# A change to a kernel

A Trainium2 kernel in Tile for eight cores. Each change is traced through the code before it is run; then its result is given, and at the end why.

## The reference

~~~python
import numpy as np
import jax
import jax.numpy as jnp
def _softmax(x, axis=-1):
    return jax.nn.softmax(x, axis=axis)
def _gelu(x):
    return jax.nn.gelu(x, approximate=True)
def _silu(x):
    return jax.nn.silu(x)
def _sigmoid(x):
    return jax.nn.sigmoid(x)
def _layernorm(x, axis=-1, eps=1e-05):
    m = jnp.mean(x, axis=axis, keepdims=True)
    v = jnp.var(x, axis=axis, keepdims=True)
    return (x - m) / jnp.sqrt(v + eps)
def _scatter_add(tgt, idx, src, axis=0):
    return tgt.at[idx].add(src)
def _segment_sum(src, seg, n):
    return jax.ops.segment_sum(src, seg, n)
kernel_name = 'mk_seq_preln_d1_jaxref_r8_932339'
def setup_float32(seed: int=0):
    np.random.seed(seed)
    _w = jnp.asarray
    def _L0_attn_setup():
        import jax, jax.numpy as jnp
        import numpy as np
        B, N, D_IN, D_OUT = (4, 256, 128, 128)
        key = jax.random.key(0)
        k = jax.random.split(key, 6)
        x = jax.random.normal(k[0], (B, N, D_IN), dtype=jnp.float32)
        sc_in = 1.0 / np.sqrt(D_IN)
        sc_out = 1.0 / np.sqrt(D_OUT)
        W_spin = jax.random.uniform(k[1], (D_OUT, D_IN), jnp.float32, -sc_in, sc_in)
        b_spin = jax.random.uniform(k[2], (D_OUT,), jnp.float32, -sc_in, sc_in)
        W_global = jax.random.uniform(k[3], (D_OUT, D_OUT), jnp.float32, -sc_out, sc_out)
        W_J = jax.random.uniform(k[4], (D_OUT, D_OUT), jnp.float32, -sc_out, sc_out)
        beta = jnp.ones((1,), dtype=jnp.float32)
        return {'x': x, 'W_spin': W_spin, 'b_spin': b_spin, 'W_global': W_global, 'W_J': W_J, 'beta': beta}
    _L0_attn_in = _L0_attn_setup()
    def _L0_ffn_setup():
        import jax, jax.numpy as jnp
        import numpy as np
        E, K, D, H = (8, 2, 128, 256)
        B, S = (1, 128)
        def _grouped_swiglu(x_sorted, counts, w1, w2, w3):
            if hasattr(jax.lax, 'ragged_dot'):
                gs = counts.astype(jnp.int32)
                h = jax.nn.silu(jax.lax.ragged_dot(x_sorted, w1, gs)) * jax.lax.ragged_dot(x_sorted, w3, gs)
                return jax.lax.ragged_dot(h, w2, gs)
            pos = jnp.arange(x_sorted.shape[0])
            eid = jnp.searchsorted(jnp.cumsum(counts), pos, side='right')
            out = jnp.zeros((x_sorted.shape[0], w2.shape[-1]), x_sorted.dtype)
            for e in range(w1.shape[0]):
                xm = jnp.where((eid == e)[:, None], x_sorted, 0.0)
                he = jax.nn.silu(xm @ w1[e]) * (xm @ w3[e])
                out = out + he @ w2[e]
            return out
        key = jax.random.key(0)
        k0, k1, k2, k3, k4 = jax.random.split(key, 5)
        sD = 1.0 / np.sqrt(D)
        sH = 1.0 / np.sqrt(H)
        return {'hidden_states': jax.random.normal(k0, (B, S, D), jnp.float32), 'gate_w': jax.random.normal(k1, (E, D), jnp.float32) * sD, 'w1': jax.random.normal(k2, (E, D, H), jnp.float32) * sD, 'w2': jax.random.normal(k3, (E, H, D), jnp.float32) * sH, 'w3': jax.random.normal(k4, (E, D, H), jnp.float32) * sD}
    _L0_ffn_in = _L0_ffn_setup()
    _d = {'L0_attn_x': _L0_attn_in['x'], 'L0_attn_W_spin': _L0_attn_in['W_spin'], 'L0_attn_b_spin': _L0_attn_in['b_spin'], 'L0_attn_W_global': _L0_attn_in['W_global'], 'L0_attn_W_J': _L0_attn_in['W_J'], 'L0_attn_beta': _L0_attn_in['beta'], 'L0_ffn_gate_w': _L0_ffn_in['gate_w'], 'L0_ffn_w1': _L0_ffn_in['w1'], 'L0_ffn_w2': _L0_ffn_in['w2'], 'L0_ffn_w3': _L0_ffn_in['w3']}
    _x0 = _d['L0_attn_x']
    _d['L0_attn_x'] = jax.random.normal(jax.random.fold_in(jax.random.key(0), 1), (2, 1024, 128), dtype=_x0.dtype)
    del _x0
    return _d
def reference_float32(L0_attn_x, L0_attn_W_spin, L0_attn_b_spin, L0_attn_W_global, L0_attn_W_J, L0_attn_beta, L0_ffn_gate_w, L0_ffn_w1, L0_ffn_w2, L0_ffn_w3):
    def _L0_attn_ref(x, W_spin, b_spin, W_global, W_J, beta):
        import jax, jax.numpy as jnp
        import numpy as np
        B, N, D_IN, D_OUT = (4, 256, 128, 128)
        s = jnp.einsum('bni,oi->bno', x, W_spin) + b_spin
        mean_field = jnp.mean(s, axis=1, keepdims=True)
        global_influence = jnp.einsum('bmd,od->bmo', mean_field, W_global)
        energy_fields = jnp.einsum('bnd,od->bno', s, W_J)
        scale = 1.0 / jnp.sqrt(jnp.float32(s.shape[2]))
        scores = jnp.einsum('bnd,bmd->bnm', energy_fields, s) * scale
        affinities = jax.nn.softmax(scores, axis=-1)
        local_field = jnp.einsum('bnm,bmd->bnd', affinities, s)
        return jnp.tanh(beta * (s + global_influence + local_field))
    def _L0_ffn_ref(hidden_states, gate_w, w1, w2, w3):
        import jax, jax.numpy as jnp
        import numpy as np
        E, K, D, H = (8, 2, 128, 256)
        B, S = (1, 128)
        def _grouped_swiglu(x_sorted, counts, w1, w2, w3):
            if hasattr(jax.lax, 'ragged_dot'):
                gs = counts.astype(jnp.int32)
                h = jax.nn.silu(jax.lax.ragged_dot(x_sorted, w1, gs)) * jax.lax.ragged_dot(x_sorted, w3, gs)
                return jax.lax.ragged_dot(h, w2, gs)
            pos = jnp.arange(x_sorted.shape[0])
            eid = jnp.searchsorted(jnp.cumsum(counts), pos, side='right')
            out = jnp.zeros((x_sorted.shape[0], w2.shape[-1]), x_sorted.dtype)
            for e in range(w1.shape[0]):
                xm = jnp.where((eid == e)[:, None], x_sorted, 0.0)
                he = jax.nn.silu(xm @ w1[e]) * (xm @ w3[e])
                out = out + he @ w2[e]
            return out
        x = hidden_states.reshape(-1, D)
        N = x.shape[0]
        scores = jax.nn.softmax(x @ gate_w.T, axis=-1)
        top_scores, sel = jax.lax.top_k(scores, K)
        sel_flat = sel.T.reshape(-1)
        scores_flat = top_scores.T.reshape(-1)
        order = jnp.argsort(sel_flat, stable=True)
        tok_sorted = order % N
        scores_sorted = scores_flat[order]
        counts = jnp.bincount(sel_flat, length=E)
        x_sorted = x[tok_sorted]
        y = _grouped_swiglu(x_sorted, counts, w1, w2, w3)
        weighted = y * scores_sorted[:, None]
        out = jnp.zeros((N, D), x.dtype).at[tok_sorted].add(weighted)
        return out.reshape(hidden_states.shape)
    x = L0_attn_x
    x = x + _L0_attn_ref(_layernorm(x, axis=-1), L0_attn_W_spin, L0_attn_b_spin, L0_attn_W_global, L0_attn_W_J, L0_attn_beta)
    x = x + _L0_ffn_ref(_layernorm(x, axis=-1), L0_ffn_gate_w, L0_ffn_w1, L0_ffn_w2, L0_ffn_w3)
    return x
_drawn_inputs = setup_float32
def setup_float32(seed=0):
    import zlib
    import numpy as np
    out = dict(_drawn_inputs(seed))
    spreads = {}
    factors = {'L0_attn_W_J': 3.144}
    for name, (base, spread) in spreads.items():
        noise = np.random.default_rng([zlib.crc32(name.encode()), seed]).standard_normal(out[name].shape)
        drawn = base * np.exp(spread * noise) if base else spread * noise
        out[name] = jnp.asarray(drawn.astype(out[name].dtype))
    for name, factor in factors.items():
        out[name] = (out[name] * factor).astype(out[name].dtype)
    return out
def setup_inputs():
    return {k: jnp.asarray(v).astype(jnp.bfloat16) for k, v in setup_float32(0).items()}
def reference(**inputs):
    out = reference_float32(**{k: v.astype(jnp.float32) for k, v in inputs.items()})
    return jax.tree.map(lambda v: v.astype(jnp.bfloat16), out)
~~~

## The kernel

This version passes the check below.

~~~python
import math
import concourse.bass as bass
from concourse import mybir
from concourse.libnrt import PhysicalAddress, get_dma_mask_from_physical, logical_to_physical_core_id
ACT = mybir.ActivationFunctionType
ALU = mybir.AluOpType
AX = mybir.AxisListType
ET = mybir.EngineType
BF = mybir.dt.bfloat16
F32 = mybir.dt.float32
I32 = mybir.dt.int32
GROUPS = [list(range(8))]
NK, D, NQ, E, H = 1024, 128, 256, 8, 256
EPS = 1e-5
LIM = 50.0
ORDER = """
bn0 bn1 ag0 bn3 ag1 bn2 ve0 ag3 w2624:0 Tw ag2 bn5 pw0 Bmm ve1 WT bn7 Bs bn6 pw1 ag7 w384:4 Hmm nmr0 Amb ag6 n1_ n0_
Tg ve3 bn4 Hs pw3 nmr1 ag5 betaf w128:0 F0 ag4 n3_ n2_ ve2 xT0 TT pw2 nmr3 w576:1 F1 n7_ Amm n6_ GWm SG1 xT1 AT n4_ V0
GW n5_ F3 ST00 sq sk0 F2 xT3 ST10 xT2 EX00 NR MF nm V1 EX10 ST01 mf fl ST11 sk1 EX01 SG2 PV00 sg w256:3 PV01 EX11 IF
rec0 PV10 fd0 PV11 th0 rec1 rs0 fd1 b20 th1 a20 LOAD v20 rs1 p20 b21 a21 n20 v21 w3648:0 T20 p21 x2T0 w704:0 U100 n21
L0 U300 si00 mx0 T21 U101 df0 x2T1 U102 tg0 mk0 hs00 L1 U113 dn0 rc0 U110 mx1 si01 wg0 m300 df1 U112 e10 mk1 G00 tg1
e20 si02 G01 dn1 e30 U103 gm00 si12 U111 rc1 wn0 U301 wg1 gm01 si03 D00 G10 hs01 y00 G11 gm10 U302 si10 m301 U303 gs11
m302 U311 U310 si11 gm11 D02 hs11 m303 D01 U312 hs10 y01 U313 m311 m312 D03 si13 hs13 o0 D12 m310 D11 m313 D10 e11 D13
e21 e31 o1
""".split()
BANK = dict(
    item.split("=")
    for item in """
Bp=1 Tp=0 Hp=2 Gp=4 tp0=5 tp1=6 tp2=4 tp3=2 Ap=3 ST00=5 ST01=1 ST10=6 ST11=4 nrm=3 V0=1 V1=2 gw=7 mfp=7 sgp=0 zp0=5
xp0=7 lp0=2 gb00=2 gb01=1 h100=6 h300=1 yq0=2 h101=4 h301=5 Y=4 h102=5 h302=1 h103=4 h303=5 zp1=3 xp1=0 lp1=3 gb10=0
gb11=4 h110=6 h310=0 h111=3 h311=6 h112=0 h312=1 h113=7 h313=3
""".split()
)
ON = dict(
    item.split("=")
    for item in """
gm11=ACT m300=POOL m301=POOL m310=ACT m311=POOL m313=ACT mf=DVE n0=ACT n3=ACT n6=ACT raw00=1 sg=ACT sk1=DVE xT0=DVE
xT1=DVE xT2=DVE xT3=DVE
""".split()
)
FREE_BANKS = "0123"
def input_shard_spec():
    return {"L0_attn_x": ("core_a", None, None)}
def kernel(tc, ins, outs):
    nc = tc.nc
    PE, DVE, SC, PL, SP = nc.tensor, nc.vector, nc.scalar, nc.gpsimd, nc.sync
    ENG = {"DVE": DVE, "ACT": SC, "POOL": PL}
    x = ins["L0_attn_x"][0]
    out = outs[0]
    with (
        tc.tile_pool(name="sb", bufs=1) as cp,
        tc.tile_pool(name="ps", bufs=1, space=bass.MemoryType.PSUM) as pp,
    ):
        def sb(name, shape, dt=F32):
            return cp.tile(shape, dt, name=name)
        xr = x.rearrange("(c p t) d -> c p t d", c=4, p=128)
        xo = x.rearrange("(c t p) d -> c p t d", c=4, p=128)
        xb = sb("xb", [128, 8, D], BF)
        for arm in tc.SwitchCoreId([ET.SP], n=128):
            own = arm.logical % 4
            for c in range(4):
                SP.dma_start(out=xb[:, 2 * c : 2 * c + 2, :], in_=(xr if c else xo)[(own + c) % 4])
        W = sb("W", [128, D], BF)
        Wg = sb("Wg", [128, D], BF)
        WJ = sb("WJ", [128, D], BF)
        bcol = sb("bcol", [128, 1], BF)
        beta = sb("beta", [128, 1], BF)
        gw = sb("gw", [8, D], BF)
        w1 = sb("w1", [128, E, H], BF)
        w3 = sb("w3", [128, E, H], BF)
        w2 = sb("w2", [128, E, 2, D], BF)
        SP.dma_start(out=bcol[:], in_=ins["L0_attn_b_spin"].rearrange("(p o) -> p o", o=1))
        SP.dma_start(out=Wg[:], in_=ins["L0_attn_W_global"][:, :])
        SP.dma_start(out=gw[:], in_=ins["L0_ffn_gate_w"][:, :])
        SP.dma_start(out=beta[:], in_=ins["L0_attn_beta"].rearrange("(o p) -> o p", o=1).to_broadcast([128, 1]))
        SP.dma_start(out=w1[:], in_=ins["L0_ffn_w1"].rearrange("e d h -> d e h"))
        SP.dma_start(out=w3[:], in_=ins["L0_ffn_w3"].rearrange("e d h -> d e h"))
        SP.dma_start(out=w2[:], in_=ins["L0_ffn_w2"].rearrange("e (p c) d -> p e c d", c=2))
        ones = sb("ones", [128, 512], BF)
        ident = sb("ident", [128, 128], BF)
        nident = sb("nident", [128, 128], BF)
        ident2 = sb("ident2", [128, 128], BF)
        scratch = sb("scratch", [128, 1])
        epst = sb("epst", [128, 1])
        nhalf = sb("nhalf", [128, 2])
        ybuf = nc.dram_tensor("ybuf", [8, 2, 128, D], BF)
        osb = sb("osb", [128, 2, D], BF)
        st, mv, ve, rstd, nmr = sb("st", [128, 8, 6]), sb("mv", [128, 8, 2]), sb("ve", [128, 8]), sb("rstd", [128, 8]), sb("nmr", [128, 8])
        xn = sb("xn", [128, 8, D], BF)
        xnT = sb("xnT", [128, NK], BF)
        sk = sb("sk", [128, 8, D + 1], BF)
        AT = sb("AT", [128, NQ], BF)
        sq = sb("sq", [128, NQ], BF)
        nmax = sb("nmax", [128, 1])
        flag = sb("flag", [128, 1], I32)
        Bs, Hs, WT = sb("Bs", [128, D], BF), sb("Hs", [128, D], BF), sb("WT", [128, D], BF)
        TT = sb("TT", [128, D + 8], BF)
        WgT, gwT = TT[:, 0:D], TT[:, D : D + 8]
        GW = sb("GW", [128, D], BF)
        betaf = sb("betaf", [128, 1])
        mx, mxb = sb("mx", [128, 2, 2]), sb("mxb", [128, 2], BF)
        PT = sb("PT", [128, 2, 8, 128], BF)
        mf = sb("mf", [128, 1], BF)
        sg = sb("sg", [128, 2, D])
        h, th, fld = sb("h", [128, 2, D]), sb("th", [128, 2, D]), sb("fld", [128, 2, D])
        rden = sb("rden", [128, 2])
        st2, mv2, ve2, rs2 = sb("st2", [128, 2, 6]), sb("mv2", [128, 2, 2]), sb("ve2", [128, 2]), sb("rs2", [128, 2])
        x2 = sb("x2", [128, 2, D], BF)
        x2T = sb("x2T", [128, 2, 128], BF)
        sl = sb("sl", [128, 2, 4, 4, 128], BF)
        hh = sb("hh", [128, 2, 4, 4, 128], BF)
        h3s = sb("h3s", [128, 2, 4, 4, 128], BF)
        top, df, tg, dn, ee, mk = (sb(n, [128, 2, 8]) for n in ("top", "df", "tg", "dn", "ee", "mk"))
        es = sb("es", [128, 2])
        wgt = sb("wgt", [128, 2, 8], BF)
        wgn = sb("wgn", [128, 2, 8])
        xg = sb("xg", [128, 2, E, 128], BF)
        gs = sb("gs", [128, 2, E, 128], BF)
        acc = sb("acc", [128, 2, D])
        live = {}
        def ps(name, shape=(128, 512), dt=F32):
            if name not in live:
                live[name] = pp.tile(list(shape), dt, tag=f"bank{BANK[name]}", name=name)
            return live[name]
        def evac(name, dst, src, scale=1.0):
            if ON.get(name, "ACT") == "ACT":
                SC.activation(out=dst, in_=src, func=ACT.Copy, scale=scale)
            elif scale == 1.0:
                DVE.tensor_copy(out=dst, in_=src)
            else:
                DVE.tensor_scalar(out=dst, in0=src, scalar1=scale, scalar2=None, op0=ALU.mult)
        stages = {}
        def stage(name):
            def put(fn):
                stages[name] = fn
                return fn
            return put
        def filler(cols, bank):
            wt = pp.tile([128, 512], F32, tag=f"bank{bank}", name="warm")
            while cols > 0:
                PE.matmul(wt[:, 0 : min(512, cols)], lhsT=ones[:, 0:128], rhs=ones[:, 0 : min(512, cols)], start=True, stop=True)
                cols -= 512
        def q4(ap):
            return ap.rearrange("p (f q) -> p f q", f=4)
        @stage("Bmm")
        def _():
            PE.matmul(ps("Bp")[:, 0:D], lhsT=WJ[:], rhs=W[:], start=True, stop=True)
        @stage("Bs")
        def _():
            evac("Bs", Bs[:], ps("Bp")[:, 0:D])
        @stage("Tw")
        def _():
            PE.transpose(ps("Tp", [128, D], BF)[:], W[:], ident[:])
        @stage("WT")
        def _():
            evac("WT", WT[:], ps("Tp")[:])
        @stage("Hmm")
        def _():
            PE.matmul(ps("Hp", [128, D])[:], lhsT=W[:], rhs=Bs[:], start=True, stop=True)
        @stage("Hs")
        def _():
            evac("Hs", Hs[:], ps("Hp")[:])
        @stage("Tg")
        def _():
            gp = ps("Gp", [128, D + 8], BF)
            PE.transpose(gp[:, 0:D], Wg[:], ident[:])
            PE.transpose(gp[:, D : D + 8], gw[:], ident[0:8, 0:8])
        @stage("TT")
        def _():
            evac("TT", TT[:], ps("Gp")[:])
        @stage("GWm")
        def _():
            PE.matmul(ps("gw", [128, D])[:], lhsT=W[:], rhs=WgT, start=True, stop=True)
        @stage("GW")
        def _():
            evac("GW", GW[:], ps("gw")[:])
        @stage("betaf")
        def _():
            SC.activation(out=betaf[:], in_=beta[:], func=ACT.Copy)
        def ln1(t):
            @stage(f"bn{t}")
            def _():
                DVE.bn_stats(out=st[:, t, :], in_=xb[:, t, :])
            @stage(f"ag{t}")
            def _():
                DVE.bn_aggr(out=mv[:, t, :], in_=st[:, t, :])
            @stage(f"n{t}_")
            def _():
                on = ON.get(f"n{t}", "DVE")
                if on == "ACT":
                    SC.activation(
                        out=xn[:, t, :], in_=xb[:, t, :], func=ACT.Identity, scale=rstd[:, t : t + 1],
                        bias=nmr[:, t : t + 1],
                    )
                else:
                    ENG[on].tensor_scalar(
                        out=xn[:, t, :], in0=xb[:, t, :], scalar1=mv[:, t, 0:1], scalar2=rstd[:, t : t + 1],
                        op0=ALU.subtract, op1=ALU.mult,
                    )
        def ln1_pair(c):
            s2 = slice(2 * c, 2 * c + 2)
            @stage(f"ve{c}")
            def _():
                DVE.tensor_scalar(out=ve[:, s2], in0=mv[:, s2, 1], scalar1=EPS, scalar2=None, op0=ALU.add)
            @stage(f"pw{c}")
            def _():
                PL.tensor_tensor(out=rstd[:, s2], in0=ve[:, s2], in1=nhalf[:], op=ALU.pow)
            @stage(f"nmr{c}")
            def _():
                DVE.scalar_tensor_tensor(
                    out=nmr[:, s2], in0=mv[:, s2, 0], scalar=-1.0, in1=rstd[:, s2], op0=ALU.mult, op1=ALU.mult
                )
            @stage(f"F{c}")
            def _():
                tp = ps(f"tp{c}", [128, 2 * D], BF)
                for i in range(2):
                    PE.transpose(tp[:, i * D : (i + 1) * D], xn[:, 2 * c + i, :], ident[:])
            @stage(f"xT{c}")
            def _():
                evac(f"xT{c}", xnT[:, c * 256 : (c + 1) * 256], ps(f"tp{c}")[:])
        for t in range(8):
            ln1(t)
        for c in range(4):
            ln1_pair(c)
        @stage("Amb")
        def _():
            PE.matmul(ps("Ap", [128, NQ])[:], lhsT=Bs[:], rhs=bcol[:].to_broadcast([128, NQ]), start=True, stop=False)
        @stage("Amm")
        def _():
            PE.matmul(ps("Ap")[:], lhsT=Hs[:], rhs=xnT[:, 0:NQ], start=False, stop=True)
        @stage("AT")
        def _():
            evac("AT", AT[:], ps("Ap")[:], scale=1.0 / math.sqrt(D))
        @stage("sq")
        def _():
            ENG[ON.get("sq", "DVE")].tensor_tensor(out=sq[:], in0=AT[:], in1=AT[:], op=ALU.mult)
        @stage("NR")
        def _():
            PE.matmul(ps("nrm", [128, NQ])[:], lhsT=ones[:, 0:128], rhs=sq[:], start=True, stop=True)
        @stage("nm")
        def _():
            DVE.tensor_reduce(out=nmax[:], in_=ps("nrm")[:], axis=AX.X, op=ALU.max)
        @stage("fl")
        def _():
            DVE.tensor_scalar(out=flag[:], in0=nmax[:], scalar1=LIM * LIM / D, scalar2=None, op0=ALU.is_gt)
        def scoresT(bank, t, b, stop):
            for i in range(4):
                kt = 4 * b + i
                PE.matmul(
                    bank[:, i * 128 : (i + 1) * 128], lhsT=xnT[:, kt * 128 : (kt + 1) * 128],
                    rhs=AT[:, t * 128 : (t + 1) * 128], start=(i == 0), stop=(stop and i == 3), skip_group_check=True,
                )
        def expo(bank, t, b):
            SC.activation(out=PT[:, t, 4 * b : 4 * b + 4, :], in_=q4(bank[:]), func=ACT.Exp)
        def pv(zp, t, b):
            for kt in range(4 * b, 4 * b + 4):
                PE.matmul(zp[:], lhsT=PT[:, t, kt, :], rhs=sk[:, kt, :], start=(kt == 0), stop=(kt == 7))
        def attention(t):
            for b in range(2):
                stages[f"ST{t}{b}"] = lambda t=t, b=b: scoresT(ps(f"ST{t}{b}"), t, b, True)
                stages[f"EX{t}{b}"] = lambda t=t, b=b: expo(ps(f"ST{t}{b}"), t, b)
                stages[f"PV{t}{b}"] = lambda t=t, b=b: pv(ps(f"zp{t}", [128, D + 1]), t, b)
            @stage(f"rec{t}")
            def _():
                DVE.reciprocal(out=rden[:, t : t + 1], in_=ps(f"zp{t}")[:, D : D + 1])
            @stage(f"fd{t}")
            def _():
                DVE.scalar_tensor_tensor(
                    out=fld[:, t, :], in0=ps(f"zp{t}")[:, 0:D], scalar=rden[:, t : t + 1], in1=sg[:, t, :],
                    op0=ALU.mult, op1=ALU.add,
                )
            @stage(f"th{t}")
            def _():
                SC.activation(out=th[:, t, :], in_=fld[:, t, :], func=ACT.Tanh, scale=betaf[:])
            @stage(f"rs{t}")
            def _():
                DVE.tensor_tensor(out=h[:, t, :], in0=th[:, t, :], in1=xb[:, t, :], op=ALU.add)
            @stage(f"b2{t}")
            def _():
                DVE.bn_stats(out=st2[:, t, :], in_=h[:, t, :])
            @stage(f"a2{t}")
            def _():
                DVE.bn_aggr(out=mv2[:, t, :], in_=st2[:, t, :])
            @stage(f"v2{t}")
            def _():
                DVE.tensor_scalar(out=ve2[:, t : t + 1], in0=mv2[:, t, 1:2], scalar1=EPS, scalar2=None, op0=ALU.add)
            @stage(f"p2{t}")
            def _():
                PL.tensor_tensor(out=rs2[:, t : t + 1], in0=ve2[:, t : t + 1], in1=nhalf[:, 0:1], op=ALU.pow)
            @stage(f"n2{t}")
            def _():
                DVE.tensor_scalar(
                    out=x2[:, t, :], in0=h[:, t, :], scalar1=mv2[:, t, 0:1], scalar2=rs2[:, t : t + 1],
                    op0=ALU.subtract, op1=ALU.mult,
                )
            @stage(f"T2{t}")
            def _():
                PE.transpose(ps(f"xp{t}", [128, 128], BF)[:], x2[:, t, :], ident[:])
            @stage(f"x2T{t}")
            def _():
                if ON.get(f"x2T{t}", "DVE") == "DVE":
                    DVE.tensor_copy(out=x2T[:, t, :], in_=ps(f"xp{t}")[:])
                else:
                    SC.activation(out=x2T[:, t, :], in_=ps(f"xp{t}")[:], func=ACT.Copy)
        for t in range(2):
            attention(t)
        def values(g):
            @stage(f"V{g}")
            def _():
                vp = ps(f"V{g}", [128, 4, D])
                for i in range(4):
                    kt = 4 * g + i
                    PE.matmul(vp[:, i, :], lhsT=xnT[:, kt * 128 : (kt + 1) * 128], rhs=WT[:], start=True, stop=True)
            stages[f"sk{g}"] = lambda: evac(f"sk{g}", sk[:, 4 * g : 4 * g + 4, 0:D], ps(f"V{g}")[:])
        for g in range(2):
            values(g)
        @stage("MF")
        def _():
            mp = ps("mfp", [128, 1])
            for kt in range(8):
                PE.matmul(mp[:], lhsT=xn[:, kt, :], rhs=ones[:, 0:1], start=(kt == 0), stop=(kt == 7))
        @stage("mf")
        def _():
            evac("mf", mf[:], ps("mfp")[:], scale=1.0 / NK)
        @stage("SG1")
        def _():
            sp = ps("sgp", [128, 2, D])
            for t in range(2):
                PE.matmul(
                    sp[:, t, :], lhsT=xnT[:, t * 128 : (t + 1) * 128], rhs=WT[:], start=(t == 0), stop=False,
                    skip_group_check=True,
                )
                for rhs in (WgT, ident2[:]):
                    PE.matmul(
                        sp[:, t, :], lhsT=bcol[:].to_broadcast([128, 128]), rhs=rhs, start=False, stop=False,
                        skip_group_check=True,
                    )
        @stage("SG2")
        def _():
            sp = ps("sgp")
            for t in range(2):
                PE.matmul(
                    sp[:, t, :], lhsT=mf[:].to_broadcast([128, 128]), rhs=GW[:], start=False, stop=True,
                    skip_group_check=True,
                )
        @stage("sg")
        def _():
            if ON.get("sg", "DVE") == "DVE":
                DVE.tensor_copy(out=sg[:], in_=ps("sgp")[:])
            else:
                SC.activation(out=sg[:], in_=ps("sgp")[:], func=ACT.Copy)
        @stage("LOAD")
        def _():
            SC.activation(out=scratch[:], in_=epst[:], func=ACT.Silu)
        def safe_softmax():
            for t in range(2):
                banks = [pp.tile([128, 512], F32, tag=f"bank{FREE_BANKS[i]}", name="Ss") for i in range(2)]
                for hf in range(2):
                    PE.matmul(
                        banks[hf][:], lhsT=AT[:, t * 128 : (t + 1) * 128], rhs=xnT[:, hf * 512 : (hf + 1) * 512],
                        start=True, stop=True,
                    )
                    DVE.tensor_reduce(out=mx[:, t, hf : hf + 1], in_=banks[hf][:], axis=AX.X, op=ALU.max)
                DVE.tensor_tensor(out=mxb[:, t : t + 1], in0=mx[:, t, 0:1], in1=mx[:, t, 1:2], op=ALU.max)
                for b in range(2):
                    bank = pp.tile([128, 512], F32, tag=f"bank{FREE_BANKS[b]}", name="STs")
                    scoresT(bank, t, b, False)
                    PE.matmul(
                        q4(bank[:]), lhsT=mxb[:, t : t + 1].to_broadcast([128, 128]),
                        rhs=nident[:].unsqueeze(1).to_broadcast([128, 4, 128]), start=False, stop=True,
                        skip_group_check=True,
                    )
                    expo(bank, t, b)
            for b in range(2):
                pv(ps("zp0"), 0, b)
        def router(t):
            @stage(f"L{t}")
            def _():
                PE.matmul(ps(f"lp{t}", [128, 8])[:], lhsT=x2T[:, t, :], rhs=gwT, start=True, stop=True)
            @stage(f"mx{t}")
            def _():
                DVE.max(out=top[:, t, :], in_=ps(f"lp{t}")[:])
            @stage(f"df{t}")
            def _():
                DVE.tensor_scalar(
                    out=df[:, t, :], in0=ps(f"lp{t}")[:], scalar1=top[:, t, 0:1], scalar2=None, op0=ALU.subtract
                )
            @stage(f"mk{t}")
            def _():
                DVE.tensor_scalar(
                    out=mk[:, t, :], in0=ps(f"lp{t}")[:], scalar1=top[:, t, 1:2], scalar2=2.0, op0=ALU.is_ge, op1=ALU.mult
                )
            @stage(f"tg{t}")
            def _():
                SC.activation(out=tg[:, t, :], in_=df[:, t, :], func=ACT.Tanh, scale=0.5)
            @stage(f"dn{t}")
            def _():
                DVE.tensor_scalar(
                    out=dn[:, t, :], in0=tg[:, t, :], scalar1=-1.0, scalar2=1.0, op0=ALU.mult, op1=ALU.add
                )
            @stage(f"rc{t}")
            def _():
                DVE.reciprocal(out=dn[:, t, :], in_=dn[:, t, :])
            @stage(f"wg{t}")
            def _():
                DVE.scalar_tensor_tensor(
                    out=wgt[:, t, :], in0=dn[:, t, :], scalar=0.5, in1=mk[:, t, :], op0=ALU.subtract, op1=ALU.mult
                )
            @stage(f"e1{t}")
            def _():
                DVE.tensor_scalar(
                    out=ee[:, t, :], in0=dn[:, t, :], scalar1=2.0, scalar2=-1.0, op0=ALU.mult, op1=ALU.add
                )
            @stage(f"e2{t}")
            def _():
                DVE.tensor_reduce(out=es[:, t : t + 1], in_=ee[:, t, :], axis=AX.X, op=ALU.add)
            @stage(f"e3{t}")
            def _():
                DVE.reciprocal(out=es[:, t : t + 1], in_=es[:, t : t + 1])
            @stage(f"wn{t}")
            def _():
                DVE.tensor_scalar(out=wgn[:, t, :], in0=wgt[:, t, :], scalar1=es[:, t : t + 1], scalar2=None, op0=ALU.mult)
        raw = [[p for p in range(4) if ON.get(f"raw{t}{p}") == "1"] for t in range(2)]
        first = {}
        def gates(t, g):
            es4 = [e for p in (2 * g, 2 * g + 1) if p not in raw[t] for e in (2 * p, 2 * p + 1)]
            if not es4:
                return
            n = len(es4)
            sl4 = slice(es4[0], es4[0] + n)
            on = ON.get(f"gm{t}{g}", "DVE")
            @stage(f"G{t}{g}")
            def _():
                gb = ps(f"gb{t}{g}", [128, 4, 128])
                for i, e in enumerate(es4):
                    PE.matmul(
                        gb[:, i, :], lhsT=wgt[:, t, e : e + 1].to_broadcast([128, 128]), rhs=ident[:], start=True, stop=True
                    )
            @stage(f"gs{t}{g}")
            def _():
                SC.activation(out=gs[:, t, sl4, :], in_=ps(f"gb{t}{g}")[:, 0:n, :], func=ACT.Copy)
            @stage(f"gm{t}{g}")
            def _():
                (PL if on == "POOL" else DVE).tensor_tensor(
                    out=xg[:, t, sl4, :], in0=ps(f"gb{t}{g}")[:, 0:n, :] if on == "DVE" else gs[:, t, sl4, :],
                    in1=x2T[:, t, :].unsqueeze(1).to_broadcast([128, n, 128]), op=ALU.mult,
                )
        def mm_up(hp, w, t, p, rhs):
            for i in range(2):
                for c in range(2):
                    PE.matmul(hp[:, 2 * i + c, :], lhsT=w[:, 2 * p + i, c::2], rhs=rhs(2 * p + i), start=True, stop=True)
        def pair(t, p):
            on = ON.get(f"m3{t}{p}", "DVE")
            @stage(f"U1{t}{p}")
            def _():
                mm_up(ps(f"h1{t}{p}", [128, 4, 128]), w1, t, p, lambda e: x2T[:, t, :])
            @stage(f"si{t}{p}")
            def _():
                SC.activation(out=sl[:, t, p], in_=ps(f"h1{t}{p}")[:], func=ACT.Silu)
            @stage(f"U3{t}{p}")
            def _():
                mm_up(
                    ps(f"h3{t}{p}", [128, 4, 128]), w3, t, p,
                    (lambda e: x2T[:, t, :]) if p in raw[t] else (lambda e: xg[:, t, e, :]),
                )
            @stage(f"hs{t}{p}")
            def _():
                SC.activation(out=h3s[:, t, p], in_=ps(f"h3{t}{p}")[:], func=ACT.Copy)
            @stage(f"m3{t}{p}")
            def _():
                (PL if on == "POOL" else DVE).tensor_tensor(
                    out=hh[:, t, p], in0=ps(f"h3{t}{p}")[:] if on == "DVE" else h3s[:, t, p], in1=sl[:, t, p], op=ALU.mult
                )
            @stage(f"D{t}{p}")
            def _():
                for i in range(2):
                    for c in range(2):
                        e = 2 * p + i
                        if p in raw[t]:
                            y = ps(f"yq{t}", [128, 4, D])[:, 2 * raw[t].index(p) + i, :]
                            key, start = f"yq{t}", f"yq{t}" not in first
                        else:
                            y = ps("Y", [128, 2, D])[:, t, :]
                            key, start = "Y", "Y" not in first
                        first[key] = True
                        PE.matmul(
                            y, lhsT=hh[:, t, p, 2 * i + c, :], rhs=w2[:, e, c, :], start=start, stop=(c == 1),
                            skip_group_check=True,
                        )
        def gated_sum(t):
            todo = [e for p in raw[t] for e in (2 * p, 2 * p + 1)]
            for i, e in enumerate(todo):
                @stage(f"y{t}{e}")
                def _(i=i, e=e):
                    DVE.scalar_tensor_tensor(
                        out=acc[:, t, :], in0=ps(f"yq{t}")[:, i, :], scalar=wgn[:, t, e : e + 1],
                        in1=acc[:, t, :] if i else h[:, t, :], op0=ALU.mult, op1=ALU.add,
                    )
            @stage(f"o{t}")
            def _():
                DVE.scalar_tensor_tensor(
                    out=osb[:, t, :], in0=ps("Y")[:, t, :], scalar=es[:, t : t + 1],
                    in1=acc[:, t, :] if todo else h[:, t, :], op0=ALU.mult, op1=ALU.add,
                )
        for t in range(2):
            router(t)
            for g in range(2):
                gates(t, g)
            for p in range(4):
                pair(t, p)
            gated_sum(t)
        with tc.manual_schedule(engines={ET.PE, ET.DVE, ET.Activation, ET.Pool}):
            PL.dma_start(out=W[:], in_=ins["L0_attn_W_spin"][:, :])
            PL.dma_start(out=WJ[:], in_=ins["L0_attn_W_J"][:, :])
            DVE.memset(ones[:], 1.0)
            DVE.memset(epst[:], 0.0)
            PL.affine_select(
                out=ident[:], in_=ones[:, 0:128], pattern=[[-1, 128]], compare_op=ALU.is_equal,
                fill=0.0, base=0, channel_multiplier=1,
            )
            SC.activation(out=scratch[:], in_=epst[:], func=ACT.Exp)
            DVE.memset(nhalf[:], -0.5)
            DVE.memset(sk[:, :, D : D + 1], 1.0)
            DVE.tensor_scalar(out=nident[:], in0=ident[:], scalar1=-1.0, scalar2=None, op0=ALU.mult)
            DVE.tensor_scalar(out=ident2[:], in0=ident[:], scalar1=2.0, scalar2=None, op0=ALU.mult)
            for name in ORDER:
                if name == "IF":
                    unsafe = nc.values_load(
                        flag[0:1, 0:1], engines=[ET.PE, ET.DVE, ET.Activation], min_val=0, max_val=1,
                        skip_runtime_bounds_check_because="a comparison gives 0 or 1",
                    )
                    with tc.If(unsafe > 0):
                        safe_softmax()
                elif name[0] == "w" and ":" in name:
                    cols, bank = name[1:].split(":")
                    filler(int(cols), bank)
                else:
                    stages[name]()
        with tc.collective(replica_groups=GROUPS, shared_outs=[ybuf[:, :, :, :]], sems=2) as cc:
            for arm in tc.SwitchCoreId([ET.Pool], n=128):
                rank = arm.logical % 8
                if rank == 0:
                    total = 0
                    for r in range(1, 8):
                        src = logical_to_physical_core_id(arm.logical + r, arm.node_id_4)
                        total += bin(get_dma_mask_from_physical(src, arm.pa.phys)).count("1")
                    cc.wait_entry_barrier(synchronizes=[ybuf[:, :, :, :]])
                    for t in range(2):
                        cc.wait_inc(cc.sems[t], total, acquire=[ybuf[:, t, :, :]])
                else:
                    dst = logical_to_physical_core_id(arm.logical - rank, arm.node_id_4)
                    pa = PhysicalAddress.from_phys(dst, node_id=arm.node_id_4)
                    for t in range(2):
                        cc.remote_dma(
                            ybuf[rank, t, :, :], osb[:, t, :], remote_sem=cc.sems[t], pid=pa.pnc,
                            routing_id=pa.rid, dma_engine_mask=get_dma_mask_from_physical(arm.pa.phys, dst),
                        )
        orow = out.rearrange("b n d -> (b n) d").rearrange("(r t p) d -> r t p d", r=8, p=128)
        for arm in tc.SwitchCoreId([ET.SP], n=128):
            if arm.logical % 8 == 0:
                SP.dma_start(out=orow[0].rearrange("t p d -> p t d"), in_=osb[:])
                for t in range(2):
                    SP.dma_start(out=orow[1:8, t], in_=ybuf[1:8, t, :, :])
~~~

## The check

Each version is built for the chip and then run in the instruction-level simulator with its race detector on. The run must end, and the outputs must be finite and agree with the reference within bounds. A version can fail by a data race, a semaphore race, a deadlock, NaN or inf, wrong values, a read of memory that it has not written, or a refusal by the build. The simulator fills memory that was never written with NaN and refuses most reads of bytes that still belong to an earlier tile. Tile gives a tile its slot at its first write; tiles of one tag take their slots in the order in which the code first writes them, while other ready work may be reordered; a deadlock over slots is found when the kernel is built.

## Change 1, to the kernel above

~~~diff
--- before.py
+++ after.py
@@ -14,27 +14,27 @@
 EPS = 1e-5
 LIM = 50.0
 ORDER = """
-bn0 bn1 ag0 bn3 ag1 bn2 ve0 ag3 w2624:0 Tw ag2 bn5 pw0 Bmm ve1 WT bn7 Bs bn6 pw1 ag7 w384:4 Hmm nmr0 Amb ag6 n1_ n0_
-Tg ve3 bn4 Hs pw3 nmr1 ag5 betaf w128:0 F0 ag4 n3_ n2_ ve2 xT0 TT pw2 nmr3 w576:1 F1 n7_ Amm n6_ GWm SG1 xT1 AT n4_ V0
-GW n5_ F3 ST00 sq sk0 F2 xT3 ST10 xT2 EX00 NR MF nm V1 EX10 ST01 mf fl ST11 sk1 EX01 SG2 PV00 sg w256:3 PV01 EX11 IF
-rec0 PV10 fd0 PV11 th0 rec1 rs0 fd1 b20 th1 a20 LOAD v20 rs1 p20 b21 a21 n20 v21 w3648:0 T20 p21 x2T0 w704:0 U100 n21
-L0 U300 si00 mx0 T21 U101 df0 x2T1 U102 tg0 mk0 hs00 L1 U113 dn0 rc0 U110 mx1 si01 wg0 m300 df1 U112 e10 mk1 G00 tg1
-e20 si02 G01 dn1 e30 U103 gm00 si12 U111 rc1 wn0 U301 wg1 gm01 si03 D00 G10 hs01 y00 G11 gm10 U302 si10 m301 U303 gs11
-m302 U311 U310 si11 gm11 D02 hs11 m303 D01 U312 hs10 y01 U313 m311 m312 D03 si13 hs13 o0 D12 m310 D11 m313 D10 e11 D13
-e21 e31 o1
+bn0 bn1 bn3 ag0 ag1 bn2 ve0 ag3 w2624:0 Tw ag2 bn5 pw0 Bmm ve1 WT bn6 Bs bn7 pw1 ag6 w384:4 Hmm nmr0 Amb ag7 n0_ n1_
+Tg ve3 bn4 Hs pw3 nmr1 ag5 betaf w128:0 F0 ag4 n2_ n3_ ve2 xT0 TT pw2 nmr3 w576:1 F1 n7_ Amm n6_ GWm xT1 AT n4_ V0 GW
+n5_ F3 ST00 sq sk0 F2 xT3 ST10 xT2 EX00 NR MF nm V1 EX10 ST01 mf fl ST11 sk1 EX01 SG1 SG2 PV00 sg w256:3 PV01 EX11 IF
+rec0 PV10 fd0 PV11 th0 rec1 rs0 fd1 b20 th1 a20 LOAD v20 rs1 p20 b21 a21 n20 v21 w3648:0 T20 p21 x2T0 w704:0 U101 n21
+L0 U100 si01 mx0 T21 U103 df0 x2T1 U102 tg0 mk0 si00 L1 U111 dn0 mx1 U311 rc0 si03 mk1 U112 df1 e10 wg0 U113 tg1 e20
+hs11 dn1 G00 e30 rc1 G01 si11 wg1 e11 U110 gm00 G11 si12 m311 G10 e21 gm01 gs11 U301 U300 gs10 e31 gm11 hs01 U302 gm10
+m300 U303 si02 U312 D11 m301 m303 si10 U310 U313 hs12 m302 D00 D03 hs13 m310 m312 D01 si13 D02 wn1 D10 o0 m313 D12 y12
+D13 y13 o1
 """.split()
 BANK = dict(
     item.split("=")
     for item in """
 Bp=1 Tp=0 Hp=2 Gp=4 tp0=5 tp1=6 tp2=4 tp3=2 Ap=3 ST00=5 ST01=1 ST10=6 ST11=4 nrm=3 V0=1 V1=2 gw=7 mfp=7 sgp=0 zp0=5
-xp0=7 lp0=2 gb00=2 gb01=1 h100=6 h300=1 yq0=2 h101=4 h301=5 Y=4 h102=5 h302=1 h103=4 h303=5 zp1=3 xp1=0 lp1=3 gb10=0
-gb11=4 h110=6 h310=0 h111=3 h311=6 h112=0 h312=1 h113=7 h313=3
+xp0=7 lp0=2 gb00=1 gb01=3 h100=1 h300=0 Y=4 h101=6 h301=1 h102=5 h302=6 h103=4 h303=3 zp1=3 xp1=0 lp1=3 gb10=7 gb11=6
+h110=4 h310=0 h111=7 h311=6 yq1=1 h112=0 h312=7 h113=2 h313=5
 """.split()
 )
 ON = dict(
     item.split("=")
     for item in """
-gm11=ACT m300=POOL m301=POOL m310=ACT m311=POOL m313=ACT mf=DVE n0=ACT n3=ACT n6=ACT raw00=1 sg=ACT sk1=DVE xT0=DVE
+gm10=POOL gm11=ACT m301=POOL m311=POOL m312=POOL m313=ACT mf=DVE n1=ACT n2=ACT n6=ACT raw11=1 sg=ACT sk1=DVE xT0=DVE
 xT1=DVE xT2=DVE xT3=DVE
 """.split()
 )
@@ -59,7 +59,7 @@
         for arm in tc.SwitchCoreId([ET.SP], n=128):
             own = arm.logical % 4
             for c in range(4):
-                SP.dma_start(out=xb[:, 2 * c : 2 * c + 2, :], in_=(xr if c else xo)[(own + c) % 4])
+                SP.dma_start(out=xb[:, 2 * c : 2 * c + 2, :], in_=xr[(own + c) % 4])
         W = sb("W", [128, D], BF)
         Wg = sb("Wg", [128, D], BF)
         WJ = sb("WJ", [128, D], BF)
@@ -73,6 +73,9 @@
         SP.dma_start(out=Wg[:], in_=ins["L0_attn_W_global"][:, :])
         SP.dma_start(out=gw[:], in_=ins["L0_ffn_gate_w"][:, :])
         SP.dma_start(out=beta[:], in_=ins["L0_attn_beta"].rearrange("(o p) -> o p", o=1).to_broadcast([128, 1]))
+        xq = sb("xq", [128, 2, D], BF)
+        for arm in tc.SwitchCoreId([ET.SP], n=128):
+            SP.dma_start(out=xq[:], in_=xo[arm.logical % 4])
         SP.dma_start(out=w1[:], in_=ins["L0_ffn_w1"].rearrange("e d h -> d e h"))
         SP.dma_start(out=w3[:], in_=ins["L0_ffn_w3"].rearrange("e d h -> d e h"))
         SP.dma_start(out=w2[:], in_=ins["L0_ffn_w2"].rearrange("e (p c) d -> p e c d", c=2))
@@ -81,6 +84,7 @@
         nident = sb("nident", [128, 128], BF)
         ident2 = sb("ident2", [128, 128], BF)
         scratch = sb("scratch", [128, 1])
+        opened = sb("opened", [128, 1])
         epst = sb("epst", [128, 1])
         nhalf = sb("nhalf", [128, 2])
         ybuf = nc.dram_tensor("ybuf", [8, 2, 128, D], BF)
@@ -88,6 +92,8 @@
         st, mv, ve, rstd, nmr = sb("st", [128, 8, 6]), sb("mv", [128, 8, 2]), sb("ve", [128, 8]), sb("rstd", [128, 8]), sb("nmr", [128, 8])
         xn = sb("xn", [128, 8, D], BF)
         xnT = sb("xnT", [128, NK], BF)
+        xnq = xnT[:, 0:NQ].rearrange("d (t p) -> d p t", t=2)
+        xqT = sb("xqT", [128, 2, 128], BF)
         sk = sb("sk", [128, 8, D + 1], BF)
         AT = sb("AT", [128, NQ], BF)
         sq = sb("sq", [128, NQ], BF)
@@ -227,7 +233,7 @@
             PE.matmul(ps("Ap", [128, NQ])[:], lhsT=Bs[:], rhs=bcol[:].to_broadcast([128, NQ]), start=True, stop=False)
         @stage("Amm")
         def _():
-            PE.matmul(ps("Ap")[:], lhsT=Hs[:], rhs=xnT[:, 0:NQ], start=False, stop=True)
+            PE.matmul(ps("Ap")[:], lhsT=Hs[:], rhs=xnq, start=False, stop=True)
         @stage("AT")
         def _():
             evac("AT", AT[:], ps("Ap")[:], scale=1.0 / math.sqrt(D))
@@ -274,7 +280,7 @@
                 SC.activation(out=th[:, t, :], in_=fld[:, t, :], func=ACT.Tanh, scale=betaf[:])
             @stage(f"rs{t}")
             def _():
-                DVE.tensor_tensor(out=h[:, t, :], in0=th[:, t, :], in1=xb[:, t, :], op=ALU.add)
+                DVE.tensor_tensor(out=h[:, t, :], in0=th[:, t, :], in1=xq[:, t, :], op=ALU.add)
             @stage(f"b2{t}")
             def _():
                 DVE.bn_stats(out=st2[:, t, :], in_=h[:, t, :])
@@ -324,10 +330,11 @@
             evac("mf", mf[:], ps("mfp")[:], scale=1.0 / NK)
         @stage("SG1")
         def _():
+            PL.tensor_copy(out=xqT[:], in_=xnT[:, 0:NQ].rearrange("d (p t) -> d t p", t=2))
             sp = ps("sgp", [128, 2, D])
             for t in range(2):
                 PE.matmul(
-                    sp[:, t, :], lhsT=xnT[:, t * 128 : (t + 1) * 128], rhs=WT[:], start=(t == 0), stop=False,
+                    sp[:, t, :], lhsT=xqT[:, t, :], rhs=WT[:], start=(t == 0), stop=False,
                     skip_group_check=True,
                 )
                 for rhs in (WgT, ident2[:]):
@@ -521,6 +528,7 @@
             SC.activation(out=scratch[:], in_=epst[:], func=ACT.Exp)
             DVE.memset(nhalf[:], -0.5)
             DVE.memset(sk[:, :, D : D + 1], 1.0)
+            DVE.memset(opened[:], 0.0)
             DVE.tensor_scalar(out=nident[:], in0=ident[:], scalar1=-1.0, scalar2=None, op0=ALU.mult)
             DVE.tensor_scalar(out=ident2[:], in0=ident[:], scalar1=2.0, scalar2=None, op0=ALU.mult)
             for name in ORDER:
@@ -536,7 +544,7 @@
                     filler(int(cols), bank)
                 else:
                     stages[name]()
-        with tc.collective(replica_groups=GROUPS, shared_outs=[ybuf[:, :, :, :]], sems=2) as cc:
+        with tc.collective(replica_groups=GROUPS, shared_outs=[ybuf[:, :, :, :], opened[:]], sems=2) as cc:
             for arm in tc.SwitchCoreId([ET.Pool], n=128):
                 rank = arm.logical % 8
                 if rank == 0:
~~~

### Trace

1. Hunks in order.
   - ORDER is rewritten. SG1 moves from before `xT1` to after `EX01`, the FFN tail is reshuffled, and `y12`, `y13`, `wn1` replace `y00`, `y01`, `wn0`.
   - BANK changes the FFN banks; `yq1=1` replaces `yq0=2`.
   - ON changes `raw00` to `raw11` and moves some gate, product and normalise engines.
   - The load of `xb` uses `xr` for all four chunks.
   - A new tile `xq` [128,2,128] bf16 is loaded from `xo`.
   - New tiles are `opened` [128,1] and `xqT` [128,2,128], plus the view `xnq`.
   - Amm reads `xnq`; `rs` reads `xq`.
   - SG1 gains a Pool copy into `xqT` and uses it as lhsT.
   - `opened` gets a DVE memset and joins `shared_outs`.

2. Token layout of the loads. `xr` is `"(c p t) d -> c p t d"` with p=128, so t=2, and chunk-local token 2p+t lands at partition p, slot t. `xo` is `"(c t p) d -> c p t d"`, so token 128t+p lands at partition p, slot t. Before the change, chunk 0 (the core's own) came through `xo`, and column j of `xnT[:, 0:256]` was token j. Now chunk 0 comes through `xr`. F0 transposes `xn[:, i, :]` into columns i*128 onward, so column j holds token 2*(j mod 128) + j//128. Samples: column 0 is token 0, column 1 is token 2, column 2 is token 4, column 128 is token 1, column 255 is token 255.

3. Keys, values and mean field. `scoresT`, `values` and `MF` use tile kt of `xnT` and `xn` consistently: score tile kt and `sk[:, kt]` hold the same tokens in the same order. The softmax sum and the mean do not depend on key order, so the new layout is harmless there.

4. Does Amm put queries in natural order? `xnq = xnT[:, 0:NQ].rearrange("d (t p) -> d p t", t=2)` takes element (p,t) from column 128t+p, which is token 2p+t. Streamed with p outer and t inner, position 2p+t receives token 2p+t. First trips: position 0 from column 0 (token 0), position 1 from column 128 (token 1). Last: position 255 from column 255 (token 255). `AT` is natural, and `AT[:, t*128:(t+1)*128]` is tokens 128t to 128t+127, matching the output rows `(r t p)`. The output is [128,256] and the moving operand [128,128,2], equal in count at 256; whether the builder wants equal ranks is not printed, so nothing rests on it.

5. Does `rs` add the right residual? `xq[:, t, :]` is `xo[arm.logical % 4]`, token 128t+p at partition p, the same chunk as `own + 0`. Attention for tile t has query row p as token 128t+p, so the residual matches. The write is a DMA before the reader in program order, and Tile supplies the wait.

6. Does SG1 use natural order? The copy is `PL.tensor_copy(out=xqT[:], in_=xnT[:, 0:NQ].rearrange("d (p t) -> d t p", t=2))`. This grouping reads column 2p+t into `xqT[:, t, p]`. The consumer `sp[:, t, :]` with lhsT `xqT[:, t, :]` puts lhsT column p on output partition p, which must be token 128t+p. From step 2, column 2p+t holds token 2*((2p+t) mod 128) + (2p+t)//128. For t=0:
   - p=0: column 0, token 0, correct.
   - p=1: column 2, token 4, needed 1.
   - p=64: column 128, token 1, needed 64.

   For t=1, p=0: column 1, token 2, needed 128. At t=1, p=127: column 255, token 255, correct. The right source for (t,p)=(0,1) is column 128. The grouping is that for columns ordered (p t), whereas `xnT` is ordered (t p), as `xnq` itself assumes. Nearly every row takes another token.

7. Does any later line undo it? `sg` copies `sgp` unchanged, and `fd` adds `sg[:, t, :]` to the normalised attention row of token 128t+p. The constant parts of `sp` (bias, mean field) do not depend on the token, but `xqT.T @ WT` is s for one token. With W uniform in ±1/sqrt(128) and x normalised, that term has standard deviation about 0.58; two unrelated tokens differ by about 0.8 before `Tanh`. The value goes on into `h`, the second normalisation, the routing and the output. It is finite and far beyond bf16 rounding.

8. Is the Pool copy legal and ordered? Both operands are SBUF bf16, so the Trainium skill's ban on GPSIMD touching PSUM is not met. `xT0` writes columns 0 to 255 of `xnT` before SG1 in ORDER, and `xqT` is written before the matmuls that read it. No race or unwritten read arises.

9. Banks: could ORDER write a tile before the previous owner of its tag is finished?
   - Bank 0: WT, then SG1 to sg, the fillers, T21/x2T1, U112/si12, U300/m300, U310/m310; each release precedes the next write.
   - Bank 1: EX01, U100/si00, G00/gm00, U301/hs01, D11 (`yq1`).
   - Bank 2: sk1, L0/mk0, U113/si13.
   - Bank 3: nm, w256, PV10/fd1, L1/df1, G01/gm01, U303/m303.
   - Bank 4: EX11, U103/si03, U110/si10, D00 (`Y`).
   - Bank 5: EX00, PV00/fd0, U102/si02, U313/hs13.
   - Bank 6: EX10, U101/si01, U311/hs11, G11/gs11, U302/m302.
   - Bank 7: mf, T20/x2T0, U111/si11, G10/gs10, U312/hs12.

   No cycle appears.

10. Raw pair and gates. `raw[1]=[1]` makes gates(1,0) cover experts 0 and 1 (n=2), while U311 reads `x2T`; D11 fills `yq1` columns 0 and 1 with one start, then y12 and y13 scale by `wgn`, written by `wn1` after `e31`. `gated_sum(0)` has an empty list and o0 uses `h`. The LN stages also hold: n1 and n2 on ACT follow `nmr0` and `nmr1`, and `ve3` follows `ag6` and `ag7`.

11. `opened` is written by DVE long before the collective. The printed lines show no read of it, and how the builder treats a local shared output that `synchronizes` omits is not printed. The semaphore counts of the two remote sends are untouched.

12. Forecast: the certain fault is step 6. The self-field term for nearly every token comes from another token on every schedule, giving finite values outside the bounds. The unseen builder rules of steps 4 and 11 are only possibilities. Wrong values are expected.

Verdict before the run: it gives wrong values (chance of passing: 3 in 100).

### Result

The version gave wrong values.

~~~text
AssertionError: relative error 6.090617e-01 > 2e-2
assert 0.6090617369024167 < 0.02
~~~

## Trying a fix

Step 6 found this: the relative error 6.090617e-01 against 2e-2 comes from the Pool copy added in SG1, which fills `xqT` for `sgp` by the wrong grouping. The repair must give `xqT[:, t, p]` token 128t+p; `xnq` and `xq` already use the right order.

~~~diff
--- before.py
+++ after.py
@@ -331,5 +331,8 @@
         @stage("SG1")
         def _():
-            PL.tensor_copy(out=xqT[:], in_=xnT[:, 0:NQ].rearrange("d (p t) -> d t p", t=2))
+            PL.tensor_copy(
+                out=xqT[:].rearrange("d t (p s) -> d t p s", s=2),
+                in_=xnT[:, 0:NQ].rearrange("d (s t p) -> d t p s", s=2, t=2),
+            )
             sp = ps("sgp", [128, 2, D])
             for t in range(2):
~~~

Source column 128s+64t+p holds token 128t+2p+s, and the destination view puts it at slot 2p+s of tile t, so both sides agree for all 256 tokens. Shapes match at [128, 2, 64, 2], and the engine and ordering stay. The risks are a builder objection to the four-dimensional views, or a second value fault in the reshuffled tail that the first one hid; the traced tail makes that unlikely. Chance of passing: 88 in 100.

The patched version passed the check.

The pass confirms that the regrouped copy into `xqT` removes the value fault, and that the builder takes its four-dimensional views. The patched version was not run on a chip. The patch cures the fault with the same Pool copy, adds no wait and gives up no part of the change. The new ORDER, BANK and ON tables and `opened[:]` passed only together, so no hunk is proven alone. No other printed place needs mending.

## Why change 1 failed

The deciding rule is the code's own index arithmetic: a regrouping must split the columns in the order in which the transposes laid them down, here (t p), and SG1 split them as (p t). Over both tiles, only tokens 0, 85, 170 and 255 land in their own rows.

The kernel before change 1 loaded chunk 0 through `xo` and used `xnT[:, t * 128 : (t + 1) * 128]` directly, so token and column agreed.

No ordering is involved, so a chip executing these access patterns would take the wrong tokens too (not run).

The trace in hindsight. The forecast was right. Step 6 decided it, building on the column-to-token map of step 2; the samples in both recompute correctly, and "Nearly every row" is 252 of 256. Steps 4 and 11 left open builder behaviour that is not printed: the shape of `xnq` beside a flat output, and `opened[:]` in `shared_outs`. The failing version was built and ran to a value comparison, and the patched version keeps both lines, so neither breaks this check. The trace named no second fault, and the run of the patched version showed none.

To carry over. When a load changes which token sits in which column, write the column-to-token formula and test every regrouping of that buffer at an index such as p=1, because the end indices can be fixed points of a wrong permutation.
